# A change to a kernel

A Trainium2 kernel in raw Bass. Each change is traced through the code before it is run; then its result is given, and at the end why.

## The inputs

From the reference program:

~~~python
kernel_name = 'mk_decoder_postln_d2_seqx_r4_e1c7a7'
~~~

The reference program's inputs, by name, type and shape:

~~~text
x: float32 [8, 256, 256]
ctx_1024: float32 [8, 120, 256]
mask_BxSxS2_ik0: int32 [8, 256, 120]
L0_attn_W_Q: float32 [16, 64, 256]
L0_attn_W_K: float32 [16, 64, 256]
L0_attn_W_V: float32 [16, 64, 256]
L0_attn_W_O: float32 [16, 256, 64]
L0_xattn_W: float32 [256, 256]
L0_xattn_b: float32 [256]
L0_ffn_gate_w: float32 [256, 8]
L0_ffn_dense_1_w: float32 [8, 1024, 256]
L0_ffn_dense_1_b: float32 [8, 1024]
L0_ffn_dense_2_w: float32 [8, 256, 512]
L0_ffn_dense_2_b: float32 [8, 256]
L1_attn_Wq: float32 [256, 256]
L1_attn_Wk: float32 [256, 256]
L1_attn_Wv: float32 [256, 256]
L1_attn_gate_w: float32 [256, 256]
L1_attn_gate_b: float32 [256]
L1_attn_p_w: float32 [256, 256]
L1_attn_p_b: float32 [256]
L1_attn_out_w: float32 [256, 256]
L1_attn_out_b: float32 [256]
L1_attn_clock_w: float32 [256, 16]
L1_attn_clock_b: float32 [16]
L1_attn_ln1_g: float32 [256]
L1_attn_ln1_b: float32 [256]
L1_attn_ln2_g: float32 [256]
L1_attn_ln2_b: float32 [256]
L1_attn_mlp_w1: float32 [256, 1024]
L1_attn_mlp_b1: float32 [1024]
L1_attn_mlp_w2: float32 [1024, 256]
L1_attn_mlp_b2: float32 [256]
L1_xattn_Wq: float32 [256, 256]
L1_xattn_Wk: float32 [256, 256]
L1_xattn_Wv: float32 [256, 256]
L1_xattn_Wp: float32 [256, 256]
L1_xattn_bp: float32 [256]
L1_ffn_W_r: float32 [256, 256]
L1_ffn_W_k: float32 [256, 256]
L1_ffn_W_v: float32 [256, 256]
L1_ffn_mu_r: float32 [256]
L1_ffn_mu_k: float32 [256]
~~~

## The kernel

This version passes the check below. Parts that the changes do not touch are left out, as marked.

~~~python
import concourse.bass as bass
from concourse import mybir
from contextlib import ExitStack
import numpy as np
F32 = mybir.dt.float32
I32 = mybir.dt.int32
U32 = mybir.dt.uint32
ALU = mybir.AluOpType
ACT = mybir.ActivationFunctionType
AX = mybir.AxisListType
B, S, D = 8, 256, 256
S2 = 120
P = 128
KD = D // P
GB = 2
G = B // GB
GT = GB * S
NT = GT // P
TILES = B * S // P
EPS = 1e-5
H0, DH0 = 16, 64
E0 = H0 * DH0
PAIRS0 = H0 // 2
# ... lines 24 to 32 left out
HX, DHX = 4, 64
CAUSAL = P + S
class Memory:
    WORDS = 48 * 1024
    def __init__(self, nc, ctx):
        self.words = ctx.enter_context(nc.sbuf_tensor("words", [P, self.WORDS], F32))
        self.psum = ctx.enter_context(nc.psum_tensor("bank", [P, 8 * 512], F32))
        self.bank = [self.psum[:, i * 512:(i + 1) * 512] for i in range(8)]
# ... lines 41 to 60 left out
class Norm:
    def __init__(self, mem, name, y=None, product=True, turned=True):
# ... lines 63 to 68 left out
        if turned:
            self.turned = mem.sem(f"{name}_turned")
# ... lines 71 to 75 left out
        self.inv = mem.take([P, NT])
# ... lines 77 to 80 left out
    last = dve.bn_aggr(n.mv[:, t, :], n.bn[:, t, :])
# ... lines 82 to 89 left out
def norm_rstd(pool, g, n, eps, minus_half):
# ... lines 91 to 94 left out
    pool.tensor_tensor(n.inv[:, :], n.var[:, :], minus_half, ALU.pow).then_inc(n.rstd, 1)
def norm_turn(pe, g, n, rows, banks, ident):
    for t in range(NT):
# ... lines 98 to 102 left out
        last.then_inc(n.turned, 1)
def norm_copy(act, g, n, banks, out):
    for t in range(NT):
        act.wait_ge(n.turned, NT * g + t + 1)
        act.activation(out(t), banks[t % 2][:, 0:D].rearrange("p (k n) -> p k n", k=KD),
                       ACT.Copy).then_inc(n.copied, 1)
# ... lines 109 to 116 left out
def attention_layers(nc, dram, memory, keep):
    with ExitStack() as ctx:
        sb = memory.take
        bank = memory.bank
        sem = memory.sem
        w1, w2, b1, b2 = keep["experts"]
        ident = keep["ident"]
        wq, wk, wv = (sb([P, KD, E0]) for _ in range(3))
        wo = sb([P, PAIRS0, D])
        wx = sb([P, KD, D])
        bx = sb([P, KD])
        gate_w = sb([P, KD, NE])
        minus_half, eps = sb([P, NT]), sb([P, NT])
        mask0 = sb([P, CAUSAL])
# ... lines 131 to 138 stand in the diff
        turning = sb([P, 2 * OH * P])
        probt = cut(turning, 0, (2, 2, CAUSAL))
        latehots = cut(turning, 0, (OH, 2, P))
        firsthots = sb([P, OH // 2, 2, P])
        weighthots = wv[:, :, :].rearrange("p k (h r n) -> p (k h) r n", r=2, n=P)
        tokenhots = xt[:, :, :].rearrange("p k (h r n) -> p (k h) r n", r=2, n=P)
        zt = sb([P, PAIRS0, GT])
        x1, x1t = sb([P, NT, D]), sb([P, KD, GT])
        mem, memt = sb([S2, GB, D]), sb([P, KD, GB, S2])
        maski, maskf = sb([P, NT, S2], I32), sb([P, NT, S2])
        qx = sb([P, KD, GT])
# ... lines 150 to 155 stand in the diff
        lane, earlier, ones = sb([P, P]), sb([P, P]), sb([P, P])
        token, expert, number = sb([P, TILES]), sb([P, NT, NE]), sb([P, SLOT_TILES])
        both, running = sb([P, NT, NE]), sb([P, TILES + 1, NE])
        picked, high = sb([P, 2, NT, NE]), sb([P, 2, NT])
# ... lines 160 to 169 left out
        scores, shifted, exped, probs = sem("scores"), sem("shifted"), sem("exped"), sem("probs")
        tposed, tcopied, heads, zcopied = sem("tposed"), sem("tcopied"), sem("heads"), sem("zcopied")
        xmm, qxr, masked, inverted = sem("xmm"), sem("qxr"), sem("masked"), sem("inverted")
        xlogit, xshift, xexp, xtp, xtc = (sem(n) for n in ("xlogit", "xshift", "xexp", "xtp", "xtc"))
        gmm, gread, gdiff, gexp = sem("gmm"), sem("gread"), sem("gdiff"), sem("gexp")
        tables, chosen, counted, ranked = sem("tables"), sem("chosen"), sem("counted"), sem("ranked")
        hotlow, hothigh, lasthigh, placed, gathered, selected, sourced = (sem(n) for n in (
            "hotlow", "hothigh", "lasthigh", "placed", "tabled", "selected", "sourced"))
        n1, n2 = Norm(memory, "n1"), Norm(memory, "n2")
# ... lines 179 to 189 stand in the diff
        HALF = NCH // 2
        LOADS = 3 + GB
        TURN1, QUERIES, LOGITS, TURNX, SUMS, TURN2, GATE = 3, 5, 7, 10, 12, 15, 17
        CHOOSE, COUNT, RANK = 19, 21, 23
# ... lines 194 to 199 stand in the diff
            return range(HALF0 * b, HALF0 * b + HALF0)
        def both_of(n):
            return bank[n][:, :].rearrange("p (k n) -> p k n", k=KD)
        def hot(n):
# ... lines 204 to 218 left out
        def _(sp):
# ... lines 220 to 233 left out
            for g in range(G):
# ... lines 235 to 237 left out
                else:
                    sp.wait_ge(zcopied, UNITS * G)
# ... lines 240 to 245 left out
                if g + 1 < G:
                    sp.wait_ge(n1.added, NT * g + NT)
# ... lines 248 to 253 left out
            sp.wait_ge(rowsout, 16 * NT * G)
        @block.gpsimd
        def _(pool):
# ... lines 257 to 287 left out
            def last_rstd(n, b):
                h = slice(HALF0 * b, HALF0 * b + HALF0)
                pool.wait_ge(n.stats, FINAL + b + 1)
                pool.tensor_tensor(n.var[:, h], n.mv[:, h, 1], eps[:, h], ALU.add)
                pool.drain()
                pool.tensor_tensor(n.inv[:, h], n.var[:, h], minus_half[:, h], ALU.pow).then_inc(n.rstd, 1)
            for g in range(G):
                for j in range(UNITS):
# ... lines 296 to 302 stand in the diff
                        pool.wait_ge(ranked, 1)
                        one_hot(j // 4)
                    if g == FINAL and j % 2 == 0:
                        pool.wait_ge(ranked, 2)
                        one_hot(OH // 2 + j // 2)
                if g < FINAL:
                    norm_rstd(pool, g, n1, eps[:, :], minus_half[:, :])
# ... lines 310 to 312 left out
            last_rstd(n1, 0)
            one_hot(OH + 6)
            one_hot(OH + 7)
            pool.wait_ge(ranked, G - 1)
            pool.wait_ge(heads, UNITS * G)
            for n in range(2 * OH, 2 * OH + 6):
                one_hot(n)
            last_rstd(n1, 1)
# ... lines 321 to 324 left out
            pool.wait_ge(ranked, G)
            for n in range(3 * OH, 3 * OH + OH // 2):
                one_hot(n)
            pool.wait_ge(ranked, G + 1)
# ... lines 329 to 331 left out
        def _(pe):
            def project(g, c):
                if c == 0:
                    pe.wait_ge(xloaded, 16 * g + 16)
                if g == 0 and c in (0, PAIRS0, QK):
                    pe.wait_ge({0: qweights, PAIRS0: kweights, QK: vweights}[c], 16)
                if HALF * g + c // 2 >= 1:
                    pe.wait_ge((ev_act, ev_dve)[c % 2], HALF * g + c // 2)
                for k in range(KD):
                    if c < QK:
                        w, r = (wq if c < PAIRS0 else wk)[:, k, tok(c % PAIRS0)], xt[:, k, :]
# ... lines 343 to 347 left out
            def unit_scores(g, i):
                b, m = i // PAIRS0, i % PAIRS0
                if i >= 2:
                    pe.wait_ge(shifted, UNITS * g + i - 1)
                for t in range(2):
                    for n in range(2):
                        r = slice(DH0 * n, DH0 * n + DH0)
                        last = pe.matmul(bank[SCORES[i % 2][n]][:, t * P:t * P + P * (t + 1)],
                                         kt[r, m, b * S + t * P:b * S + (t + 1) * P],
                                         qt[r, m, b * S:b * S + P * (t + 1)], start=True, stop=True)
# ... lines 358 to 379 stand in the diff
                for t in range(NT):
                    pe.wait_ge(n.normed, NT * g + t + 1)
                    if t >= 2:
                        pe.wait_ge(n.copied, NT * g + t - 1)
                    for k in range(KD):
                        last = pe.transpose(bank[banks[t % 2]][:, tok(k)], rows(t)[:, tok(k)], ident[:, :])
                    last.then_inc(n.turned, 1)
            def tail_queries(g):
                pe.wait_ge(n1.copied, NT * g + NT)
                for c in range(KD):
                    for k in range(KD):
                        last = pe.matmul(bank[4 + c][:, :], wx[:, k, tok(c)], x1t[:, k, :], start=k == 0, stop=k == KD - 1)
# ... lines 392 to 402 left out
            def tail_turn(g):
                for t in range(NT):
# ... lines 405 to 407 left out
                    pe.transpose(bank[2 + t % 2][0:S2, 0:P], probx[:, t, :], ident[:, :]).then_inc(xtp, 1)
# ... lines 409 to 440 left out
            def last_output(t):
                product = bank[HEADS[t // HALF0] + t % HALF0][:, 0:D]
                for m in range(PAIRS0):
                    last = pe.matmul(product, zt[:, m, tok(t)], wo[:, m, :], start=m == 0, stop=m == PAIRS0 - 1)
                last.then_inc(n1.product, 1)
            def last_turn(n, b, rows, out):
                for i, t in enumerate(tiles_of(b)):
                    pe.wait_ge(n.normed, NT * FINAL + t + 1)
                    for k in range(KD):
                        last = pe.transpose(bank[out][:, k * S + i * P:k * S + (i + 1) * P], rows(t)[:, tok(k)], ident[:, :])
                last.then_inc(n.turned, 1)
            def last_queries(b):
                pe.wait_ge(n1.copied, NT * FINAL + b + 1)
                for c in range(KD):
                    for k in range(KD):
                        last = pe.matmul(both_of(QUERIED[b])[:, c, :], wx[:, k, tok(c)], x1t[:, k, batch(b)], start=k == 0, stop=k == KD - 1)
                last.then_inc(xmm, 1)
# ... lines 458 to 465 left out
            def last_weights(b):
                for i, t in enumerate(tiles_of(b)):
                    pe.wait_ge(xexp, NT * FINAL + t + 1)
                    last = pe.transpose(bank[HEADS[b] + 1][0:S2, tok(i)], probx[:, t, :], ident[:, :])
                last.then_inc(xtp, 1)
            def last_sums(b):
                pe.wait_ge(xtc, NT * FINAL + b + 1)
# ... lines 473 to 475 left out
            def last_gate(b):
                pe.wait_ge(n2.copied, NT * FINAL + b + 1)
                for i, t in enumerate(tiles_of(b)):
                    for k in range(KD):
                        last = pe.matmul(bank[SCORED[b]][:, i * NE:(i + 1) * NE], x2t[:, k, tok(t)], gate_w[:, k, :],
                                         start=k == 0, stop=k == KD - 1)
                last.then_inc(gmm, 1)
            def last_count(b):
                first = NT * FINAL + HALF0 * b
                counts = bank[SUMMED[b]]
                pe.wait_ge(chosen, FINAL + b + 1)
                pe.matmul(counts[:, 0:HALF0 * NE], earlier[:, :], both[:, HALF0 * b:HALF0 * b + HALF0, :].rearrange("p t e -> p (t e)"),
                          start=True, stop=False)
                last = pe.matmul(counts[:, 0:HALF0 * NE], ones[:, :], running[:, first:first + HALF0, :].rearrange("p t e -> p (t e)"),
# ... lines 490 to 496 left out
            for g in range(G):
                pe.wait_ge(ev_act, HALF * (g + 1))
                pe.wait_ge(ev_dve, HALF * (g + 1))
                if g >= 1:
                    pe.wait_ge(n2.copied, NT * g)
# ... lines 502 to 522 stand in the diff
                if g == 0:
                    pe.wait_ge(weights, 4 * 16)
                for t in range(NT):
                    if t >= 2:
                        pe.wait_ge(n1.added, NT * g + t - 1)
                    for m in range(PAIRS0):
                        last = pe.matmul(bank[6 + t % 2][:, 0:D], zt[:, m, tok(t)], wo[:, m, :],
                                         start=m == 0, stop=m == PAIRS0 - 1)
                    last.then_inc(n1.product, 1)
                for c in range(NCH + 1):
                    if c == TURN1:
                        turn(g, n1, lambda t: x1[:, t, :], (2, 3))
                    if c == QUERIES:
                        tail_queries(g)
                    if c == LOGITS:
                        pe.wait_ge(n1.added, NT * g + NT)
# ... lines 539 to 545 left out
                        turn(g, n2, lambda t: x2(g, t), (6, 7))
                    if c == GATE:
                        tail_gate(g)
                    if c == COUNT:
# ... lines 550 to 562 stand in the diff
            last_turn(n1, 1, lambda t: x1[:, t, :], TURNED1[1])
            place(OH, OH + OH // 2)
            last_queries(1)
            last_logits(1)
            last_turn(n2, 0, lambda t: x2(FINAL, t), TURNED2[0])
# ... lines 568 to 573 left out
            last_turn(n2, 1, lambda t: x2(FINAL, t), TURNED2[1])
# ... lines 575 to 580 left out
        def target(c):
            if c < QK:
                return (qt if c < PAIRS0 else kt)[:, c % PAIRS0, :]
            c -= QK
            return v[:, c // 2, (c % 2) * 512:(c % 2 + 1) * 512]
        @block.scalar
        def _(act):
# ... lines 588 to 593 stand in the diff
                    act.activation(out[:, :, tok(t)], bank[banks[t % 2]][:, 0:D].rearrange("p (k n) -> p k n", k=KD),
                                   ACT.Copy).then_inc(n.copied, 1)
            def last_rows(n, b, source, out):
                act.wait_ge(n.turned, NT * FINAL + b + 1)
                act.activation(out[:, :, batch(b)], both_of(source), ACT.Copy).then_inc(n.copied, 1)
            def last_queries(b):
                act.wait_ge(xmm, KD * FINAL + b + 1)
                act.activation(qx[:, 0, batch(b)], both_of(QUERIED[b])[:, 0, :], ACT.Identity, bias=bx[:, 0:1])
                act.activation(qx[:, 1, batch(b)], both_of(QUERIED[b])[:, 1, :], ACT.Identity, bias=bx[:, 1:2]).then_inc(lastqueries, 1)
            def last_exponentials(b):
                for t in tiles_of(b):
                    act.wait_ge(xshift, NT * FINAL + t + 1)
                    act.activation(probx[:, t, :], probx[:, t, :], ACT.Exp, bias=negx[:, t:t + 1], scale=-1.0,
                                   accum_out=sumx[:, t:t + 1]).then_inc(xexp, 1)
            def last_weights(b):
                act.wait_ge(xtp, NT * FINAL + b + 1)
                act.activation(probxt[:, HALF0 * b:HALF0 * b + HALF0, :],
                               bank[HEADS[b] + 1][0:S2, 0:HALF0 * P].rearrange("p (t n) -> p t n", t=HALF0), ACT.Copy).then_inc(xtc, 1)
            def last_gate(b):
                h = slice(HALF0 * b, HALF0 * b + HALF0)
                act.wait_ge(gdiff, FINAL + b + 1)
                act.activation(ge[:, h], gd[:, h], ACT.Exp).then_inc(gexp, 1)
# ... lines 616 to 638 stand in the diff
                    act.wait_ge(weights, 4 * 16)
                for c in range(NCH + 1):
                    if c == TURN1:
                        rows_copy(g, n1, (2, 3), x1t)
                    if c == QUERIES:
                        act.wait_ge(xmm, KD * g + 1)
                        act.activation(qx[:, 0, :], bank[4][:, :], ACT.Identity, bias=bx[:, 0:1]).then_inc(qxr, 1)
                    if c == LOGITS:
                        for t in range(NT):
                            act.wait_ge(xshift, NT * g + t + 1)
                            act.activation(probx[:, t, :], probx[:, t, :], ACT.Exp, bias=negx[:, t:t + 1], scale=-1.0,
                                           accum_out=sumx[:, t:t + 1]).then_inc(xexp, 1)
                    if c == TURNX:
                        for t in range(NT):
                            act.wait_ge(xtp, NT * g + t + 1)
                            act.activation(probxt[:, t, :], bank[2 + t % 2][0:S2, 0:P], ACT.Copy).then_inc(xtc, 1)
                    if c == TURN2:
                        rows_copy(g, n2, (6, 7), x2t)
                    if c == GATE:
                        act.wait_ge(gdiff, g + 1)
                        act.activation(ge[:, :], gd[:, :], ACT.Exp).then_inc(gexp, 1)
                    if c < NCH and c % 2 == 0:
                        leave(g + 1, c)
            last_queries(0)
            last_exponentials(0)
            last_weights(0)
            last_rows(n1, 1, TURNED1[1], x1t)
            last_queries(1)
            last_rows(n2, 0, TURNED2[0], x2t)
# ... lines 668 to 670 left out
            last_rows(n2, 1, TURNED2[1], x2t)
            last_gate(1)
        @block.vector
        def _(dve):
# ... lines 675 to 680 stand in the diff
                if g == 0:
                    dve.wait_ge(tables, 1)
                    dve.memset(running[:, 0, :], 0.0)
                dve.drain()
# ... lines 685 to 693 left out
            def rank(g, b=None):
                own = slice(0, NT) if b is None else slice(HALF0 * b, HALF0 * b + HALF0)
                tiles, number = slice(NT * g + own.start, NT * g + own.stop), own.stop - own.start
# ... lines 697 to 745 left out
            def last_output(t):
                dve.wait_ge(n1.product, NT * FINAL + t + 1)
                last = dve.tensor_tensor(n1.y[:, t, :], bank[HEADS[t // HALF0] + t % HALF0][:, 0:D], xg[:, t, :], ALU.add)
                if t % HALF0 == HALF0 - 1:
                    last.then_inc(lastadded, 1)
                last_statistics(n1, t)
            def last_rows(n, b, out):
                dve.drain()
                dve.wait_ge(n.rstd, FINAL + b + 1)
                for t in tiles_of(b):
                    dve.tensor_scalar(out(t), n.y[:, t, :], n.mv[:, t, 0:1], n.inv[:, t:t + 1],
                                      ALU.subtract, ALU.mult).then_inc(n.normed, 1)
            def last_max(b):
                dve.drain()
                dve.wait_ge(lastlogits, b + 1)
                for i, t in enumerate(tiles_of(b)):
                    dve.tensor_tensor_reduce(out=probx[:, t, :], in0=bank[HEADS[b]][:, i * S2:(i + 1) * S2], in1=maskf[:, t, :],
                                             scale=-1.0, scalar=3e38, op0=ALU.add, op1=ALU.min, accum_out=negx[:, t:t + 1]).then_inc(xshift, 1)
            def last_sums(b):
                h = slice(HALF0 * b, HALF0 * b + HALF0)
                dve.wait_ge(xexp, NT * FINAL + HALF0 * b + HALF0)
# ... lines 767 to 772 left out
            def last_gate(b):
                h = slice(HALF0 * b, HALF0 * b + HALF0)
                dve.wait_ge(gmm, FINAL + b + 1)
# ... lines 776 to 784 left out
                dve.tensor_copy(keep["at"][:, NT * FINAL + HALF0 * b:NT * FINAL + HALF0 * b + HALF0, :], at8[:, h, 0:2])
            def last_shares(b):
                h, tiles = slice(HALF0 * b, HALF0 * b + HALF0), slice(NT * FINAL + HALF0 * b, NT * FINAL + HALF0 * b + HALF0)
                first, second = (keep["weight"][:, tiles, r] for r in range(2))
                dve.wait_ge(gexp, FINAL + b + 1)
                dve.tensor_scalar(gq[:, h], ge[:, h], 1.0, None, ALU.add)
                dve.drain()
                dve.reciprocal(first, gq[:, h])
                dve.drain()
                dve.tensor_tensor(second, first, ge[:, h], ALU.mult)
            dve.wait_ge(const, 1)
            for c in range(1, NCH, 2):
                leave(0, c)
# ... lines 798 to 830 stand in the diff
                    dve.wait_ge(n1.product, NT * g + t + 1)
                    dve.tensor_tensor(n1.y[:, t, :], bank[6 + t % 2][:, 0:D], xg[:, t, :], ALU.add).then_inc(n1.added, 1)
                    norm_tile_stats(dve, g, n1, t)
                for c in range(NCH + 1):
                    if c == TURN1 - 2:
                        norm_rows(dve, g, n1, lambda t: x1[:, t, :])
# ... lines 837 to 841 left out
                    if c == LOGITS:
                        dve.drain()
                        for t in range(NT):
                            dve.wait_ge(xlogit, NT * g + t + 1)
                            dve.tensor_tensor_reduce(out=probx[:, t, :], in0=bank[6 + t % 2][:, 0:S2], in1=maskf[:, t, :],
                                                     scale=-1.0, scalar=3e38, op0=ALU.add, op1=ALU.min, accum_out=negx[:, t:t + 1]).then_inc(xshift, 1)
                    if c == SUMS:
                        dve.wait_ge(xexp, NT * g + NT)
                        dve.reciprocal(invx[:, :], sumx[:, :])
# ... lines 851 to 869 left out
                    if c == CHOOSE:
                        choose(g)
                        first, second = (keep["weight"][:, NT * g:NT * (g + 1), r] for r in range(2))
# ... lines 873 to 875 left out
                        dve.reciprocal(first, gq[:, :])
                        dve.drain()
                        dve.tensor_tensor(second, first, ge[:, :], ALU.mult)
                    if c == RANK:
                        rank(g)
# ... lines 881 to 888 stand in the diff
            last_max(1)
            last_gate(0)
            choose(FINAL, 0)
            last_sums(1)
            rank(FINAL, 0)
            last_rows(n2, 1, lambda t: x2(FINAL, t))
            last_shares(0)
            last_gate(1)
            choose(FINAL, 1)
            rank(FINAL, 1)
# ... lines 899 to 909 left out
def expert_layer(nc, dram, memory, keep):
    with ExitStack() as ctx:
        sb = memory.take
        bank = memory.bank
# ... lines 914 to 916 left out
        bias = b1[:, :, :].rearrange("p e c -> p (e c)")
        ident, chosen, rank, base, owneri, source = (keep[n] for n in ("ident", "chosen", "rank", "base", "owner", "source"))
        first = sb([P, 2, TILES])
# ... lines 920 to 934 left out
        def _(sp):
# ... lines 936 to 943 left out
            for name in ("bm1", "cols", "rope", "parity"):
                part = keep["l_" + name]
                sp.dma_start(part[:, :] if name in ("bm1", "parity") else part[:, :, :], dram[name]).then_inc(keep["rows"], 16)
# ... lines 947 to 1027 left out
        def _(act):
            def copy_rows(j):
                act.wait_ge(rturned, j + 1)
                act.activation(rowst[:, j % 2, :, :], bank[BANKR[j % 2]][:, 0:D].rearrange("p (k n) -> p k n", k=KD), ACT.Copy).then_inc(rcopied, 1)
            def sigmoid(j):
                act.wait_ge(clipped, j + 1)
                act.activation(sig[:, :], gate[:, :], ACT.Sigmoid, scale=1.702).then_inc(gated, 1)
            def copy_weights(j):
# ... lines 1036 to 1043 left out
                act.activation(halves(wfix[:, j % 2, :], 0), halves(w1[:, bass.ds(e * W1, W1)], 0), ACT.Copy).then_inc(wcopied, 1)
# ... lines 1045 to 1100 left out
def last_layers(nc, dram, memory, keep):
    with ExitStack() as ctx:
        sb = memory.take
        bank = memory.bank
        psum = memory.psum
# ... lines 1106 to 1114 left out
        ident = keep["ident"]
# ... lines 1116 to 1125 left out
        HALF = NT // 2
        n3, n4 = Norm(memory, "n3", keep["x"], product=False, turned=False), Norm(memory, "n4", keep["x"], product=False)
        n3.inv, n4.inv = powers[:, 2, :], powers[:, 3, :]
# ... lines 1129 to 1139 left out
        heads = sb([P, 5 * 1024])
# ... lines 1141 to 1145 left out
        x1 = sb([P, NT, D])
# ... lines 1147 to 1161 left out
        ssready, rnr, turning, swung, roped = (sem(n) for n in ("ssready", "rnr", "turning", "swung", "roped"))
# ... lines 1163 to 1182 left out
        def tok(t):
            return slice(t * P, (t + 1) * P)
# ... lines 1185 to 1216 left out
        def _(sp):
# ... lines 1218 to 1241 left out
            sp.wait_ge(stored, 16 * NT * G)
        @block.gpsimd
        def _(pool):
# ... lines 1245 to 1274 left out
            def add_rest(g):
                pool.tensor_tensor(keep["x"][:, bass.ts(g, NT), :], keep["x"][:, bass.ts(g, NT), :], x1[:, :, :], ALU.add).then_inc(biased1, 1)
            def rstd(g, n, b):
# ... lines 1278 to 1281 left out
                pool.tensor_tensor(n.inv[:, h], n.var[:, h], minus_half[:, 0, h], ALU.pow).then_inc(n.rstd, 1)
# ... lines 1283 to 1291 left out
            add_rows(0, 0, lambda t: x1[:, t, :]).then_inc(biased0, 1)
            add_rows(0, 1, lambda t: x(0, t))
            for b in range(GB):
                pool.wait_ge(uready, b + 1)
                pool.tensor_tensor(csum[:, :, batch(b)], csum[:, :, batch(b)], clog[:, :, batch(b)], ALU.add).then_inc(clogged, 1)
                for t in range(NT)[rows_of(b)]:
                    pool.wait_ge(turning, t + 1)
# ... lines 1299 to 1303 left out
            for p in range(1, PERIODS):
                a, r, z = stages(p)
                if z is not None:
                    pool.wait_ge(n6.turned, 2 * z + 2)
# ... lines 1308 to 1313 left out
                if a is not None:
# ... lines 1315 to 1319 left out
                    for t in range(NT):
# ... lines 1321 to 1324 left out
                        pool.wait_ge(turning, NT * a + t + 1)
# ... lines 1326 to 1354 left out
            def last_bias(b):
                pool.wait_ge(n6.turned, 2 * LAST + b + 1)
# ... lines 1357 to 1362 left out
            pool.wait_ge(n6.turned, 2 * OTHER + 2)
# ... lines 1364 to 1385 left out
        def _(pe):
# ... lines 1387 to 1390 left out
            def turn(g, n, b, rows, out):
# ... lines 1392 to 1396 left out
                last.then_inc(n.turned, 1)
# ... lines 1398 to 1420 left out
            def scores(g, units):
                q = units[0] // 2
                b, m, odd = q // 4, q % 4 // 2, q % 2
                first = units[0] - 1 if len(units) == 1 else units[0]
                if first >= 1:
                    pe.wait_ge(s1e, PAIRS1 * g + first)
# ... lines 1427 to 1568 left out
            for b in range(GB):
                pe.wait_ge(turning, HALF * b + HALF)
# ... lines 1571 to 1578 left out
            for p in range(1, PERIODS):
# ... lines 1580 to 1660 left out
                if z is not None:
# ... lines 1662 to 1667 left out
                    pe.wait_ge(turning, NT * a + 2)
# ... lines 1669 to 1679 left out
                else:
                    pe.wait_ge(turning, NT * a + 2)
                    for c in range(2, 6):
                        up(r, c)
                    pe.wait_ge(turning, NT * a + 3)
                    up(r, 6)
                    pe.wait_ge(turning, NT * a + NT)
# ... lines 1687 to 1689 left out
                else:
                    pe.wait_ge(vcop, NT * a + NT)
                    pe.wait_ge(turning, NT * a + NT)
# ... lines 1693 to 1732 left out
            def last_turn(n, b, out):
                turn(LAST, n, b, lambda t: x(LAST, t), out)
            def last_queries(b, out):
                pe.wait_ge(n6.copied, 2 * LAST + b + 1)
                for c in range(KD):
                    last = product(both(out, b)[:, c, :], [(wxq[:, k, tok(c)], x4t[:, k, batch(b)]) for k in range(KD)])
                last.then_inc(lastxq, 1)
# ... lines 1740 to 1755 left out
            pe.wait_ge(utc, QUADS1 * G)
# ... lines 1757 to 1875 left out
        def _(act):
# ... lines 1877 to 1881 left out
            def affine_copy(g, n, b, src, dst, gain, bias):
                act.wait_ge(n.turned, 2 * g + b + 1)
                for k in range(KD):
                    last = act.activation(half(dst, b)[:, k, :, :], turned_rows(src)[:, k, :, :], ACT.Identity,
                                          bias=cols[:, bias, k:k + 1], scale=cols[:, gain, k:k + 1])
                last.then_inc(n.copied, 1)
            def rectified(g, i, positive, size):
                c = FORMS[i]
                bias = cols[:, (BP, BCLK, BGATE)[c // 2], c % 2:c % 2 + 1]
                act.wait_ge(fmm, forms_of(g) + i + 1)
                act.activation(positive[:, c % 2, :], bank[4 + i % 2][:, :], ACT.Relu, bias=bias)
                act.activation(size[:, c % 2, :], bank[4 + i % 2][:, :], ACT.Abs, bias=bias).then_inc(fmread, 1)
# ... lines 1894 to 1897 left out
            def context_exp(g, b, banks=(6, 7), sm=sm):
                act.wait_ge(xshift, GB * g + b + 1)
                for i in range(HALF):
                    for h in range(HX):
                        n = 2 * i + h // 2
                        c = HX * (h % 2) + n
                        last = act.activation(sm[:, HALF * b + i, h * S2:(h + 1) * S2], bank[banks[h % 2]][:, n * S2:(n + 1) * S2], ACT.Exp,
                                              bias=xneg[:, b, c:c + 1], scale=DHX ** -0.5, accum_out=xsum[:, HALF * b + i, h:h + 1])
# ... lines 1906 to 1934 left out
            def sums_copy(g, q, banks=(6, 7)):
                act.wait_ge(xav, 4 * g + q + 1)
                act.activation(zxt[:, q % KD, q // KD * S:(q // KD + 1) * S], bank[banks[q % 2]][:, 0:S], ACT.Copy).then_inc(xz, 1)
# ... lines 1938 to 1954 left out
            def first_rectified(b, i, positive, size):
                c = FORMS[i]
                bias = cols[:, (BP, BCLK, BGATE)[c // 2], c % 2:c % 2 + 1]
# ... lines 1958 to 1964 left out
            def first_forms(b):
                part = batch(b)
# ... lines 1967 to 1990 left out
            def first_gate(b):
                part = batch(b)
# ... lines 1993 to 1998 left out
            def first_factors(b):
                part, heads_of = batch(b), slice(HALF * 32 * b, HALF * 32 * b + HALF * 32)
# ... lines 2001 to 2029 left out
            for p in range(1, PERIODS):
# ... lines 2031 to 2073 left out
                if a is not None:
                    act.wait_ge(pmaxed, gates_of(a) + 1)
                    for c in range(KD * GB):
                        part = pexps[:, c // GB, c % GB * S:(c % GB + 1) * S]
# ... lines 2078 to 2159 left out
            def last_rows(b, source):
                act.wait_ge(n6.turned, 2 * LAST + b + 1)
                act.activation(half(x4t, b), turned_rows(bank[source]), ACT.Copy).then_inc(n6.copied, 1)
# ... lines 2163 to 2231 left out
        def _(dve):
# ... lines 2233 to 2269 left out
            def sums(dst, first, second, op0):
                for m in range(KD):
                    for b in range(GB):
                        part = slice(b * S, (b + 1) * S)
# ... lines 2274 to 2308 left out
            def divide(g, t):
                dve.wait_ge(ttp, NT * g + t + 1)
                part = bank[t % 2][:, :].rearrange("p (h d) -> p h d", d=32)
# ... lines 2312 to 2409 left out
            def first_norms(b):
                part = slice(HALF * 32 * b, HALF * 32 * b + HALF * 32)
# ... lines 2412 to 2419 left out
            def first_rotations(b):
                dve.wait_ge(rnr, b + 1)
                for t in range(NT)[rows_of(b)]:
                    dve.wait_ge(swung, t + 1)
                    part = firstrb[:, t, :].rearrange("p (h d) -> p h d", d=DH1)
# ... lines 2425 to 2465 left out
            for p in range(1, PERIODS):
# ... lines 2467 to 2526 left out
                if a is not None:
# ... lines 2528 to 2534 left out
                    for t in range(NT):
                        dve.wait_ge(swung, NT * a + t + 1)
                        part = rb[:, t, :].rearrange("p (h d) -> p h d", d=DH1)
# ... lines 2538 to 2681 left out
def decoder(nc, dram):
    with ExitStack() as ctx:
        memory = Memory(nc, ctx)
# ... lines 2685 to 2688 left out
        last = memory.mark
# ... lines 2690 to 2692 left out
        first = memory.mark
        keep["experts"] = (memory.take([P, NE * W1]), memory.take([P, NE * W2]), memory.take([P, NE, 2 * FC]), memory.take([P, NE * D]))
        keep["behind"] = memory.mark
        memory.mark = Memory.WORDS - 6016
# ... lines 2697 to 2705 left out
        memory.mark = first
# ... lines 2707 to 2709 left out
        memory.mark, memory.limit = keep["behind"], Memory.WORDS - 6016
        expert_layer(nc, dram, memory, keep)
        memory.free = keep["cleared"]
        memory.mark = last
# ... lines 2714 to 2765 left out
~~~

## The check

Each version is built for the chip and then run in the instruction-level simulator with its race detector on. The run must end, and the outputs must be finite and agree with the reference within bounds. A version can fail by a data race, a semaphore race, a deadlock, NaN or inf, wrong values, a read of memory that it has not written, or a refusal by the build. The simulator fills memory that was never written with NaN and refuses most reads of bytes that still belong to an earlier tile. The race detector takes semaphore waits and drains, with what follows from them, as order. Queue order serves between TensorE's matmuls and transposes, except in the row-tile case below; on another engine it does not order a compute instruction's write after an earlier compute instruction's read, whatever the distance. It also counts as data races, when nothing orders them, two engines on one PSUM bank and 32-partition quadrant, reads included; two matmuls from different row tiles of one tiling mode into one bank and quadrant; and two Pool instructions in which different Q7 cores both read or both write the same 16 partitions, the cores being counted from each operand's start partition. A wait on an engine's compute instruction covers its earlier compute instructions. Most reads of SBUF or PSUM bytes last written under another tensor's name are refused, padding included.

## Change 1, to the kernel above

~~~diff
--- before.py
+++ after.py
@@ -131,8 +131,8 @@
         xg, xt = sb([P, NT, D]), sb([P, KD, GT])
         qt, kt = sb([P, PAIRS0, GT]), sb([P, PAIRS0, GT])
         v = sb([P, NT, E0])
-        SLOTS0 = 4
-        prob = sb([P, SLOTS0, 2, CAUSAL])
+        SLOTS0 = 5
+        prob = sb([P, SLOTS0 - 1, 2, CAUSAL])
         negmax, rowsum, inv = (sb([P, SLOTS0, 2, 2]) for _ in range(3))
         memory.mark = max(memory.mark, keep["behind"])
         OH = 2 * NT
@@ -150,6 +150,7 @@
         probx, probxt = sb([P, NT, S2]), sb([S2, NT, P])
         negx, sumx, invx = (sb([P, NT]) for _ in range(3))
         x2t = sb([P, KD, GT])
+        fifth = x2t[:, :, :].rearrange("p k n -> p (k n)")[:, 0:2 * CAUSAL].rearrange("p (n c) -> p n c", n=2)
         score8, top8 = sb([P, NT, NE]), sb([P, NT, 8])
         at8 = sb([P, NT, 8], U32)
         gd, ge, gq = (sb([P, NT]) for _ in range(3))
@@ -179,11 +180,11 @@
         lastturned, lastqueries, lastadded, lastlogits, lastsums = (sem(f"a_last{n}") for n in (
             "turned", "queries", "added", "logits", "sums"))
         UNITS = GB * PAIRS0
+        TURNS = UNITS // 2 + 3
         FINAL, HALF0 = G - 1, NT // GB
         HEADS, QUERIED, SUMMED, SCORED = (0, 2), (7, 5), (6, 4), (0, 2)
         TURNED1, TURNED2 = (6, 4), (7, 5)
         SCORES = ((0, 1), (6, 7))
-        turned = memory.psum[:, 1024:2048].rearrange("p (b n) -> p b n", b=2)[:, :, 0:CAUSAL]
         QK = 2 * PAIRS0
         VC = NT * (E0 // 512)
         NCH = QK + VC
@@ -194,6 +195,16 @@
         block = ctx.enter_context(nc.Block())
         def tok(t):
             return slice(t * P, (t + 1) * P)
+        def weights_of(j):
+            return fifth if j % SLOTS0 == SLOTS0 - 1 else prob[:, j % SLOTS0, :, :]
+        def turned(j):
+            return memory.psum[:, 1024 + 2 * CAUSAL * (j % 2):1024 + 2 * CAUSAL * (j % 2 + 1)].rearrange("p (n c) -> p n c", n=2)
+        def scored_in(p):
+            return [i for i in (2 * p - 1, 2 * p) if 0 <= i < UNITS]
+        def turned_in(p):
+            return [i for i in (2 * p - 4, 2 * p - 3) if 0 <= i < UNITS]
+        def headed_in(p):
+            return [i for i in (2 * p - 6, 2 * p - 5) if 0 <= i < UNITS]
         def batch(b):
             return slice(b * S, (b + 1) * S)
         def tiles_of(b):
@@ -296,7 +307,7 @@
                     pool.wait_ge(inverted, UNITS * g + j + 1)
                     for t in range(2):
                         c = slice(t * P, t * P + P * (t + 1))
-                        part = prob[:, j % SLOTS0, :, c]
+                        part = weights_of(j)[:, :, c]
                         last = pool.tensor_tensor(part, part, inv[:, j % SLOTS0, :, t:t + 1].to_broadcast([P, 2, P * (t + 1)]), ALU.mult)
                     last.then_inc(probs, 1)
                     if g == FINAL - 1 and j % 4 == 0:
@@ -358,22 +369,21 @@
                 last.then_inc(scores, 1)
             def unit_turn(g, j):
                 pe.wait_ge(probs, UNITS * g + j + 1)
-                if j >= 1:
-                    pe.wait_ge(tcopied, UNITS * g + j)
+                if j >= 2:
+                    pe.wait_ge(tcopied, UNITS * g + j - 1)
                 for n in range(2):
-                    for k, c in enumerate((0, P, S)):
-                        last = pe.transpose(bank[2 + n][:, k * P:(k + 1) * P],
-                                            prob[:, j % SLOTS0, n, c:c + P], ident[:, :])
+                    for c in (0, P, S):
+                        last = pe.transpose(turned(j)[:, n, c:c + P], weights_of(j)[:, n, c:c + P], ident[:, :])
                 last.then_inc(tposed, 1)
             def unit_heads(g, j):
                 b, m = j // PAIRS0, j % PAIRS0
                 pe.wait_ge(tcopied, UNITS * g + j + 1)
                 if j >= 2:
-                    pe.wait_ge(zcopied, UNITS * g + j - 1)
+                    pe.wait_ge(zcopied, UNITS * g + j // 2 * 2)
                 for k, queries, probs_of in ((0, slice(0, S), slice(0, S)), (1, slice(P, S), slice(S, S + P))):
                     for n in range(2):
                         h = 2 * m + n
-                        last = pe.matmul(bank[4 + j % 2][DH0 * n:DH0 * n + DH0, queries], v[:, 2 * b + k, h * DH0:(h + 1) * DH0],
+                        last = pe.matmul(bank[5][:, S * (j % 2):S * (j % 2) + S][DH0 * n:DH0 * n + DH0, queries], v[:, 2 * b + k, h * DH0:(h + 1) * DH0],
                                          probt[:, j % 2, n, probs_of], start=k == 0, stop=k == 1)
                 last.then_inc(heads, 1)
             def turn(g, n, rows, banks):
@@ -502,21 +512,19 @@
                     pe.wait_ge(n2.added, NT * g)
                     pe.wait_ge(gread, g)
                     pe.wait_ge(ranked, g)
-                for i in range(UNITS + 4):
-                    if i < UNITS:
+                for p in range(TURNS):
+                    for i in scored_in(p):
                         unit_scores(g, i)
-                    if g == FINAL and i == UNITS:
+                    for j in headed_in(p):
+                        unit_heads(g, j)
+                    if g == FINAL and p == TURNS - 2:
+                        last_output(1)
+                    for j in turned_in(p):
+                        unit_turn(g, j)
+                    if g == FINAL and p == TURNS - 3:
                         pe.wait_ge(zcopied, UNITS * g + PAIRS0)
                         pe.wait_ge(shifted, UNITS * g + UNITS - 1)
                         last_output(0)
-                        last_output(1)
-                    if g == FINAL and i == UNITS + 2:
-                        pe.wait_ge(shifted, UNITS * g + UNITS)
-                        last_turn(n1, 0, lambda t: x1[:, t, :], TURNED1[0])
-                    if 3 <= i < UNITS + 3:
-                        unit_turn(g, i - 3)
-                    if i >= 4:
-                        unit_heads(g, i - 4)
                 if g == FINAL:
                     break
                 pe.wait_ge(zcopied, UNITS * g + UNITS)
@@ -550,13 +558,15 @@
                         count(g)
                     if c < NCH:
                         project(g + 1, c)
-            last_queries(0)
+            pe.wait_ge(shifted, UNITS * G)
+            last_turn(n1, 0, lambda t: x1[:, t, :], TURNED1[0])
             pe.wait_ge(zcopied, UNITS * G)
             pe.wait_ge(tcopied, UNITS * G)
             last_output(2)
+            last_queries(0)
+            last_output(3)
             pe.wait_ge(loaded, 16 * LOADS * G)
             last_logits(0)
-            last_output(3)
             last_weights(0)
             last_sums(0)
             place(0, OH)
@@ -588,6 +598,21 @@
             def leave(g, c):
                 act.wait_ge(chunk, NCH * g + c + 1)
                 act.activation(target(c), bank[c % 2][:, :], ACT.Copy).then_inc(ev_act, 1)
+            def exponentials(g, i):
+                act.wait_ge(shifted, UNITS * g + i + 1)
+                for n in range(2):
+                    for t in range(2):
+                        c = slice(t * P, t * P + P * (t + 1))
+                        last = act.activation(weights_of(i)[:, n, c], weights_of(i)[:, n, c], ACT.Exp,
+                                              bias=negmax[:, i % SLOTS0, n, t:t + 1], scale=-1.0,
+                                              accum_out=rowsum[:, i % SLOTS0, n, t:t + 1])
+                last.then_inc(exped, 1)
+            def sums_copy(g, p):
+                if headed_in(p):
+                    first = headed_in(p)[0]
+                    b, m = first // PAIRS0, first % PAIRS0
+                    act.wait_ge(heads, UNITS * g + first + 2)
+                    act.activation(zt[:, m:m + 2, b * S:(b + 1) * S], both_of(5), ACT.Copy).then_inc(zcopied, 2)
             def rows_copy(g, n, banks, out):
                 for t in range(NT):
                     act.wait_ge(n.turned, NT * g + t + 1)
@@ -616,23 +641,15 @@
             for c in range(0, NCH, 2):
                 leave(0, c)
             for g in range(G):
-                for i in range(UNITS + 5):
-                    j = i - 5
-                    if 0 <= j < UNITS:
-                        b, m = j // PAIRS0, j % PAIRS0
-                        act.wait_ge(heads, UNITS * g + j + 1)
-                        act.activation(zt[:, m, b * S:(b + 1) * S], bank[4 + j % 2][:, 0:S], ACT.Copy).then_inc(zcopied, 1)
-                    if i < UNITS:
-                        act.wait_ge(shifted, UNITS * g + i + 1)
-                        for n in range(2):
-                            for t in range(2):
-                                c = slice(t * P, t * P + P * (t + 1))
-                                last = act.activation(prob[:, i % SLOTS0, n, c], prob[:, i % SLOTS0, n, c], ACT.Exp,
-                                                      bias=negmax[:, i % SLOTS0, n, t:t + 1], scale=-1.0,
-                                                      accum_out=rowsum[:, i % SLOTS0, n, t:t + 1])
-                        last.then_inc(exped, 1)
-                    if g == FINAL and j == UNITS - 3:
-                        last_rows(n1, 0, TURNED1[0], x1t)
+                for p in range(TURNS):
+                    for i in scored_in(p):
+                        if i == 2 * p:
+                            sums_copy(g, p)
+                        exponentials(g, i)
+                    if 2 * p >= UNITS:
+                        sums_copy(g, p)
+                if g == FINAL:
+                    last_rows(n1, 0, TURNED1[0], x1t)
                 if g == FINAL:
                     break
                 if g == 0:
@@ -675,6 +692,22 @@
             def leave(g, c):
                 dve.wait_ge(chunk, NCH * g + c + 1)
                 dve.tensor_copy(target(c), bank[c % 2][:, :]).then_inc(ev_dve, 1)
+            def masked_max(g, i):
+                dve.wait_ge(scores, UNITS * g + i + 1)
+                if i >= SLOTS0:
+                    dve.wait_ge(tposed, UNITS * g + i - SLOTS0 + 1)
+                for n in range(2):
+                    for t in range(2):
+                        c = slice(t * P, t * P + P * (t + 1))
+                        last = dve.tensor_tensor_reduce(out=weights_of(i)[:, n, c], in0=bank[SCORES[i % 2][n]][:, c], in1=mask0[:, c],
+                                                        scale=-DH0 ** -0.5, scalar=3e38, op0=ALU.add, op1=ALU.min,
+                                                        accum_out=negmax[:, i % SLOTS0, n, t:t + 1])
+                last.then_inc(shifted, 1)
+            def turned_copy(g, j):
+                dve.wait_ge(tposed, UNITS * g + j + 1)
+                if j >= 2:
+                    dve.wait_ge(heads, UNITS * g + j - 1)
+                dve.tensor_copy(probt[:, j % 2, :, :], turned(j)).then_inc(tcopied, 1)
             def choose(g, b=None):
                 own = slice(0, NT) if b is None else slice(HALF0 * b, HALF0 * b + HALF0)
                 tiles = slice(NT * g + own.start, NT * g + own.stop)
@@ -798,33 +831,19 @@
             for g in range(G):
                 dve.wait_ge(loaded, 16 * LOADS * (g + 1))
                 dve.tensor_scalar(maskf[:, :, :], maski[:, :, :], -1.0, 1e9, ALU.add, ALU.mult).then_inc(masked, 1)
-                for i in range(UNITS + 3):
-                    if i < UNITS:
-                        dve.wait_ge(scores, UNITS * g + i + 1)
-                        if i >= SLOTS0:
-                            dve.wait_ge(tposed, UNITS * g + i - SLOTS0 + 1)
-                        for n in range(2):
-                            for t in range(2):
-                                c = slice(t * P, t * P + P * (t + 1))
-                                last = dve.tensor_tensor_reduce(out=prob[:, i % SLOTS0, n, c], in0=bank[SCORES[i % 2][n]][:, c], in1=mask0[:, c],
-                                                                scale=-DH0 ** -0.5, scalar=3e38, op0=ALU.add, op1=ALU.min,
-                                                                accum_out=negmax[:, i % SLOTS0, n, t:t + 1])
-                        last.then_inc(shifted, 1)
-                    j = i - 1
-                    if 0 <= j < UNITS:
-                        dve.wait_ge(exped, UNITS * g + j + 1)
-                        dve.reciprocal(inv[:, j % SLOTS0, :, :], rowsum[:, j % SLOTS0, :, :]).then_inc(inverted, 1)
-                    if g == FINAL and i == UNITS:
-                        last_output(0)
-                        last_output(1)
-                    if g == FINAL and i == UNITS + 1:
-                        last_rows(n1, 0, lambda t: x1[:, t, :])
-                    j = i - 3
-                    if 0 <= j < UNITS:
-                        dve.wait_ge(tposed, UNITS * g + j + 1)
-                        if j >= 2:
-                            dve.wait_ge(heads, UNITS * g + j - 1)
-                        dve.tensor_copy(probt[:, j % 2, :, :], turned).then_inc(tcopied, 1)
+                for p in range(TURNS):
+                    for j in turned_in(p - 1):
+                        turned_copy(g, j)
+                    for i in (2 * p - 1, 2 * p):
+                        if 0 <= i - 2 < UNITS:
+                            dve.wait_ge(exped, UNITS * g + i - 1)
+                            dve.reciprocal(inv[:, (i - 2) % SLOTS0, :, :], rowsum[:, (i - 2) % SLOTS0, :, :]).then_inc(inverted, 1)
+                        if 0 <= i < UNITS:
+                            masked_max(g, i)
+                    if g == FINAL and p >= TURNS - 2:
+                        last_output(p - TURNS + 2)
+                if g == FINAL:
+                    last_rows(n1, 0, lambda t: x1[:, t, :])
                 if g == FINAL:
                     break
                 for t in range(NT):
@@ -881,8 +900,8 @@
                     if c < NCH and c % 2:
                         leave(g + 1, c)
             last_output(2)
+            last_output(3)
             last_max(0)
-            last_output(3)
             last_rows(n1, 1, lambda t: x1[:, t, :])
             last_sums(0)
             last_rows(n2, 0, lambda t: x2(FINAL, t))
~~~

### Trace

1. Hunks in order.
- `SLOTS0` becomes 5, while `prob` keeps 4 slots; `negmax`, `rowsum`, `inv` get 5.
- `fifth` is 768 words of `x2t`.
- `TURNS = UNITS // 2 + 3`; the fixed `turned` view of banks 2 and 3 goes.
- New helpers: `weights_of`, `turned(j)` (PSUM word 1024 + 768*(j%2)), `scored_in`, `turned_in`, `headed_in`.
- Pool scales `weights_of(j)`.
- PE: `unit_turn` writes `turned(j)` and waits `tcopied` one unit later; `unit_heads` uses halves of bank 5.
- PE loop runs in pairs; `last_output` and `last_turn` move.
- PE final tail: `last_queries(0)` and `last_output(3)` move.
- ACT: `exponentials`, and `sums_copy` of two units from bank 5 with `zcopied` += 2.
- DVE: `masked_max`, `turned_copy`, pair loop; `last_output(3)` before `last_max(0)`.

2. Constants: GB = 2, G = 4, UNITS = 16, TURNS = 11, CAUSAL = 384. Pair p scores (2p-1, 2p), turns (2p-4, 2p-3), heads (2p-6, 2p-5). p=0 scores 0; p=8 scores 15; p=9 turns 14 and 15; p=10 heads 14 and 15. Every unit is covered once.

3. Does the fifth slot collide with `x2t`'s own use? `x2t` has KD*GT = 1024 words per partition, and `fifth` takes 768. In g >= 1 its first writer is `masked_max(g, 4)`, behind `scores` for unit 4. PE has run the preceding gate matmuls earlier in its queue, so a wait on its score matmul covers them. Reuse by unit 9 waits `tposed` >= 16g+5, which is unit 4's transpose. In the last group, the ACT write `last_rows(n2, 0, ..., x2t)` comes after PE turned n2, behind all unit turns. The whole width c = 0..383 is fully written by the slices 0:128 and 128:384. This closes.

4. Deadlock? PE p=2: scores 3, 4, then turns 0, 1, needing `probs` 2. That needs `inverted` 2, issued by DVE at i=3, in its p=2, after `exped` 2. DVE p=3 begins with copies 0 and 1, needing `tposed` 1 and 2; PE p=3 scores 5, 6 and heads 0, 1, needing `tcopied` 2. The score of 6 needs `shifted` 5, reached in DVE p=2. ACT p=3 runs exponential 5, then `sums_copy` waiting `heads` 2, then exponential 6. DVE max 5 waits `tposed` 1, max 6 waits 2. At p=4 PE heads 2 and 3 wait `zcopied` 2, given by that ACT copy. Last trips: DVE p=10 copies 14, 15 after PE p=9 turned them, and PE p=10 heads them with `zcopied` 14, given at ACT p=9. ACT p=10 copies the last pair, giving 16. No cycle.

5. Bank 5: the heads of j and j+1 write columns 0:256 and 256:512. Unit j's group is finished before unit j+1's `start` clears bits; within a unit, the two n lie in different partition quadrants. ACT reads only after `heads` first+2, and the next pair waits `zcopied` j//2*2. No reader meets a writer.

6. Now the `turned(j)` geometry. Bank k covers words 512k to 512k+511.
- Even j: words 1024 to 1791, so bank 2 entire and bank 3 words 1536 to 1791.
- Odd j: words 1792 to 2559, so bank 3 words 1792 to 2047 and bank 4 entire.
Each 128-column transpose lies inside one bank, since 1024 and 1792 and all steps are multiples of 128; none straddles a boundary. Both parities use bank 3 on all 128 partitions.

7. Is PE's write of an odd unit into bank 3 ordered against DVE's read of the even unit from bank 3? For unit 1, `unit_turn` waits only `pe.wait_ge(probs, UNITS * g + j + 1)`; `if j >= 2` skips `tcopied`. DVE's `turned_copy(g, 0)` waits `tposed` >= 16g+1, raised by unit 0's last transpose, not by unit 1's.

8. Could another chain order them? Copy before turn 1: `probs` 2 needs `inverted` 2, issued by DVE in p=2, while copy 0 comes at the start of p=3, later in DVE's queue. So the turn does not follow the copy. Turn 1 before copy: DVE's waits before copy 0 are `exped` up to 3 and `scores` up to 5. PE issues the scores of 3 and 4 before turns 0 and 1, so those waits cover neither. No chain exists either way.

9. Middle pair: units 2 and 3. Turn 3 waits `tcopied` >= 2, which is copies 0 and 1. Copy 2 waits `tposed` >= 3. DVE has waited `tposed` 2 and `scores` 7 before it, and PE issues turn 3 after the score of 6. The same gap holds. The opposite border closes: turn 2 follows heads 0 and 1 in PE's queue, which waited `tcopied` 2, so copy 1 is done.
Last pair: turn 15 waits `tcopied` 14 and copy 14 waits `tposed` 15; also open.

10. The columns are disjoint, but the Trainium skill's PSUM page says collisions go by bank and 32-partition quadrant, disjoint columns included, and counts a TensorE write against a VectorE read. The check reports such an unordered pair as a data race.

11. Remaining places. The final PE wait `shifted` 15 covers the reads of bank 0 and bank 1 by unit 14 and earlier, before `last_output(0)` and `(1)`. `last_turn` into bank 6 waits `shifted` 64, unit 15's read of bank 6. In the last tail, `last_output(3)` moved ahead of `last_logits(0)` on PE and ahead of `last_max(0)` on DVE; PE's `last_queries(0)` needs `n1.copied`, from ACT after `last_turn`. ACT reaches it after the p=10 copy. These close on the printed lines.

12. Ranking: the first fault is in group 0, turn 1 writing bank 3 against copy 0 reading bank 3, with no ordering wait on either side, repeated for every pair. No deadlock or wrong operand comes earlier. The forecast is a data race through a PSUM bank conflict.

Verdict before the run: it fails with a data race (chance of passing: 5 in 100).

### Result

The version failed with a data race.

~~~text
PsumBankConflict: PSUM bank conflict (core 0): PE WRITE(bank) and the earlier DVE READ(bank) both use PSUM bank 3, partitions 0-31, and nothing orders them: the earlier instruction is DVE instruction #57 and engine PE is only synchronized with DVE instructions through #39.
Prior Instruction I-3257 : DVE TensorCopy wait:S[tposed]>=1 out=[dt.float32@words_set+31384:[[49152, 128], [1, 768]]] in=[dt.float32@bank_set+1024:[[4096, 128], [1, 768]]]  update:S[tcopied]++1
Current Instruction I-604 :  PE Matmult wait:S[probs]>=2 out=[dt.float32@bank_set+1792:[[4096, 128], [1, 128]]] in=[dt.float32@words_set+4160:[[49152, 128], [1, 128]], dt.float32@words_set+28914:[[49152, 128], [1, 128]]] start_tensor_calc=True stop_tensor_calc=True is_transpose=True tile_size=(128, 128) tile_position=(0, 0) 
~~~

## Trying a fix

Step 7 found this fault: I-3257 is the copy of unit 0, waiting `tposed` >= 1, and I-604 is unit 1's first transpose, waiting `probs` >= 2, both in bank 3. Each copy must wait for both turns of its pair; a PE wait would also stall the turns.

~~~diff
--- before.py
+++ after.py
@@ -705,5 +705,5 @@
                 last.then_inc(shifted, 1)
             def turned_copy(g, j):
-                dve.wait_ge(tposed, UNITS * g + j + 1)
+                dve.wait_ge(tposed, UNITS * g + j // 2 * 2 + 2)
                 if j >= 2:
                     dve.wait_ge(heads, UNITS * g + j - 1)
~~~

Copy 0 now follows turn 1, and turn 2 follows heads 0 and 1, which waited for both copies, so bank 3 closes in both directions. The new risk is a deadlock: turn 1 needs `inverted` 2, which DVE issues in p=2, before copy 0 in p=3; turn 3 needs `inverted` 4, issued before copy 2. Neither needs a later copy. A fault in the reordered last group could still be hidden. Chance of passing: 87 in 100.

The patched version passed the check.

The pass confirms that the pair's hand-over closes and that nothing deadlocks, in the simulator; the patched version was not run on a chip. The patch cures the fault and gives up the overlap of an even unit's copy with the odd unit's transposes. "Each copy must wait" is too strong: odd copies already waited for both turns, and a `tcopied` wait in each odd `unit_turn` would also do.

## Why change 1 failed

The deciding rule, stated by the message and by the Trainium skill's PSUM page, is bank and 32-partition quadrant, not address. Before the change `if j >= 1:` with `UNITS * g + j` made each turn after a group's first wait for the previous copy.

A chip would be harmed too when the accesses overlap: the same page reports `PSUM_COLLISION` and wrong read data for a TensorE write against a VectorE read.

The trace in hindsight. The forecast was right. Steps 6 to 8 decided it, and they hold. The patched version keeps `fifth`, the shared bank 5, the moved outputs and the unit counts of `tposed` and `tcopied`, so its pass supports what steps 3, 5 and 11 closed, in the simulator only. It supports step 4 with the wait of each even copy raised by one: copy 0 now needs `tposed` 2. Step 11 claims too much with "on the printed lines": the body of `last_logits` is left out. Step 5 did not treat the hand-over of bank 5 between groups, and part of the lines around it are left out. The later pairs of step 9 follow from the code; the run stopped at the first.

To carry over. When the halves of a PSUM double buffer can share a 512-word bank, as at a stride that is not a whole number of banks, list the banks of every half. Wherever one half's reader and the other half's writer are on different engines and share a bank and quadrant, check that a wait or a chain of waits orders them, even if the columns are disjoint.
